# A change to a kernel

A Trainium2 kernel in raw Bass. Each change is traced through the code before it is run; then its result is given, and at the end why.

## The inputs

The reference program's inputs, by name, type and shape:

~~~text
x: float32 [6250, 256]
src: int32 [200000]
dst: int32 [200000]
L0_gnn_W: float32 [3, 256, 256]
L0_gnn_al: float32 [3, 8, 32]
L0_gnn_ar: float32 [3, 8, 32]
L0_gnn_b: float32 [3, 256]
L0_mix_Wq: float32 [256, 256]
L0_mix_Wkv: float32 [512, 256]
L0_mix_Wproj: float32 [256, 256]
L0_mix_bproj: float32 [256]
L0_ffn_gamma: float32 [256]
L0_ffn_beta: float32 [256]
L0_ffn_Wr: float32 [256, 8]
L0_ffn_br: float32 [8]
L0_ffn_W1: float32 [8, 256, 512]
L0_ffn_b1: float32 [8, 512]
L0_ffn_W2: float32 [8, 512, 256]
L0_ffn_b2: float32 [8, 256]
~~~

## The kernel

This version passes the check below. Parts that the changes do not touch are left out, as marked.

~~~python
import numpy as np
import concourse.bass as bass
from concourse import mybir
from contextlib import ExitStack
F32 = mybir.dt.float32
BF16 = mybir.dt.bfloat16
I32 = mybir.dt.int32
U32 = mybir.dt.uint32
ALU = mybir.AluOpType
ACT = mybir.ActivationFunctionType
AX = mybir.AxisListType
P = 128
N = 6250
E = 200000
C = 256
H = 8
D = C // H
LAYERS = 3
NT = -(-N // P)
NP = NT * P
CH = 4
SLOT = CH * P
RING = 4
CELL = 64
CELLS = -(-E // (CELL * P))
EP = CELLS * CELL * P
NO_NODE = 65536
BIG = 4096
EXT = C + 3 * H
MSG = H * (D + 1)
ROW = MSG + 2 * H
UV = 2 * H
EXPERTS = 8
HID = 512
HB = HID // P
# ... lines 36 to 42 stand in the diff
    2 * P + 3 * NT + 1 + 2 * CELLS, 2 * P + 3 * NT + 2 + 2 * CELLS, 3 * P + 3 * NT + 2 + 2 * CELLS,
    4 * P + 3 * NT + 2 + 2 * CELLS)
K_ALL = K_NODE + NT + 1
def constants():
    k = np.zeros((P, K_ALL), np.float32)
    p = np.arange(P)[:, None]
    k[:, K_ID:K_IOTA] = np.eye(P)
    k[:, K_IOTA:K_BASE] = np.arange(P)
# ... lines 51 to 61 left out
def build(nc, a, out):
    es = ExitStack()
    with es:
        def sb(name, shape, dt=F32):
            return es.enter_context(nc.sbuf_tensor(name, shape, dt))
        def sem(name):
            return es.enter_context(nc.semaphore(name))
# ... lines 69 to 73 left out
        ident, iota = kc[:, K_ID:K_IOTA], kc[:, K_IOTA:K_BASE]
        ones = kc[:, K_ONE:K_ONE + P]
        node = kc[:, K_NODE:K_ALL]
        base, valid = kc[:, K_BASE:K_VALID], kc[:, K_VALID:K_CELL]
# ... lines 78 to 84 left out
        w1 = sb("w1", [P, EXPERTS, 2, HID])
        w2 = sb("w2", [P, EXPERTS, HB, C])
        b1 = sb("b1", [P, EXPERTS * HB])
        b2 = sb("b2", [EXPERTS, C])
        wr = sb("wr", [P, 2, EXPERTS])
# ... lines 90 to 92 left out
        uv = sb("uv", [P, NT, UV])
        uvb = sb("uvb", [P, 3, NT + 1, UV], BF16)
        meta = sb("meta", [P, RING, CH, 2], I32)
        dstb = sb("dstb", [P, RING, SLOT], I32)
        gat = sb("gat", [P, RING, CH, ROW])
        dl = sb("dl", [P, CH])
        sel = sb("sel", [P, CH, P])
        selT = sb("selT", [P, CH, P], BF16)
        lg2 = sb("lg2", [P, CH, UV])
        lg = sb("lg", [P, CH, H])
        ex = sb("ex", [P, CH, H])
        msg = sb("msg", [P, CH, MSG])
        zb = sb("zb", [P, MSG], BF16)
        ctl = sb("ctl", [1, NT, 4], I32)
        small = sb("small", [P, 512])
        ismall = sb("ismall", [P, 64], I32)
# ... lines 109 to 114 left out
        xn = sb("xn", [P, 2, C])
        xT = sb("xT", [P, 2, 2, P])
        hrow = sb("hrow", [P, 2, ROW])
        rec = sb("rec", [P, H])
        region = sb("region", [P, 3456])
        dcell = region[:, 0:CELLS * CELL].bitcast(I32).rearrange("p (a b) -> p a b", b=CELL)
        albc = region[:, 1600:1600 + LAYERS * C].rearrange("p (l c) -> p l c", c=C)
# ... lines 122 to 127 stand in the diff
        vx = region[:, 1792:1792 + C + 1]
        ctxm = region[:, 2060:2316].rearrange("p (b n) -> p b n", b=2)
        ksx = region[:, 2316:2572].rearrange("p (b n) -> p b n", b=2)
        qTs = region[:, 2572:2828].rearrange("p (b n) -> p b n", b=2)
        den = region[:, 2828:3084]
        ats = region[:, 3084:3340]
# ... lines 134 to 140 stand in the diff
            return x.rearrange("p (h d) -> p h d", h=H)
        bank = [es.enter_context(nc.psum_tensor(f"bank{i}", [P, 512], F32)) for i in range(8)]
        acc = bank[0]
        uv_p = bank[2]
        tp = bank[3]
        hp = bank[4]
        x_in, k_in, w_in, d_in, late_in = map(sem, ("x_in", "k_in", "w_in", "d_in", "late_in"))
        ext_ready, var_ready, std_ready, flags_ready, flagsT_ready, slots_ready, sums_ready, ctl_ready = map(
            sem, ("ext_ready", "var_ready", "std_ready", "flags_ready", "flagsT_ready", "slots_ready", "sums_ready",
                  "ctl_ready"))
        ctl_out, ctl_in, zeros_ready = sem("ctl_out"), sem("ctl_in"), sem("zeros_ready")
        xn_ready, xn_free, xT_psum, xT_ready = map(sem, ("xn_ready", "xn_free", "xT_psum", "xT_ready"))
# ... lines 153 to 164 stand in the diff
                  "ctx_done", "ctx_ready"))
        qT_in, at_psum, ats_ready, o_psum, o_free = map(sem, ("qT_in", "at_psum", "ats_ready", "o_psum", "o_free"))
        f_var, f_std, f_var2, f_std2 = map(sem, ("f_var", "f_std", "f_var2", "f_std2"))
        f_xn, f_tp, f_xT, f_lg, f_d, f_t, f_w, f_wT_p, f_wT, f_b2, f_h, f_g, f_y, f_yd, f_acc = map(
            sem, ("f_xn", "f_tp", "f_xT", "f_lg", "f_d", "f_t", "f_w", "f_wT_p", "f_wT", "f_b2", "f_h", "f_g",
                  "f_y", "f_yd", "f_acc"))
        f_out = [sem("f_out0"), sem("f_out1")]
        ROWS = [[16 * (NT // 2 + 2), 16 * (NT // 2 + 1)]] + [[16 * (NT + 1), 0]] * (LAYERS - 1)
        LATE = 12
        FRONT, BACK = range(0, CH // 2), range(CH // 2, CH)
        block = es.enter_context(nc.Block())
        def tile_ctl(eng, T):
# ... lines 177 to 182 stand in the diff
        TOTAL_MAX = NT * SLOTS_MAX
        @block.sync
        def _(sp):
            sp.dma_start(dcell, a["dst"].rearrange("(p a b) -> p a b", p=P, b=CELL)).then_inc(d_in, 16)
            sp.dma_start(kc[:], a["consts"]).then_inc(k_in, 16)
            sp.dma_start(res[:], a["x"].rearrange("(t p) c -> p t c", p=P)).then_inc(x_in, 16)
            for l in range(LAYERS):
                sp.dma_start(wext[:, l, :, 0:C], a["W"][l].rearrange("(k p) c -> p k c", p=P)).then_inc(w_in, 16)
            sp.dma_start(albc, a["al"].rearrange("(a l) c -> a l c", a=1).to_broadcast([P, LAYERS, C])).then_inc(w_in, 16)
            sp.dma_start(arbc, a["ar"].rearrange("(a l) c -> a l c", a=1).to_broadcast([P, LAYERS, C])).then_inc(w_in, 16)
            for dst, src in ((b_bc[:], a["b"].rearrange("(a l) c -> a l c", a=1).to_broadcast([P, LAYERS, C])),
# ... lines 194 to 199 left out
                             (w2[:, :, :, :], a["W2"].rearrange("e (k p) c -> p e k c", p=P)),
                             (b1[:], a["b1"]), (b2[:], a["b2"]), (gb[:], a["gb"]),
                             (wr[:], a["Wr"].rearrange("(k p) c -> p k c", p=P))):
                sp.dma_start(dst, src).then_inc(late_in, 16)
            sp.wait_ge(ctl_ready, 1)
            sp.dma_start(ctl_d, ismall[0:NT, 4:8]).then_inc(ctl_out, 16)
            sp.wait_ge(ctl_out, 16)
            sp.dma_start(ctl[:], ctl_d.rearrange("(a t) c -> a t c", a=1)).then_inc(ctl_in, 16)
            sp.wait_ge(ctl_in, 16)
# ... lines 209 to 215 stand in the diff
                                 a["dst"][bass.ds(edge, SLOT)].rearrange("(a e) -> a e", a=1).to_broadcast([P, SLOT])
                                 ).then_inc(dst_in[l], 16)
# ... lines 218 to 223 stand in the diff
                    with sp.Fori(0, n_T) as k:
                        edge = nc.s_assert_within(start + k * SLOT, 0, EP - SLOT,
                                                  skip_runtime_bounds_check_because="a tile's slots end inside the padding")
                        load_slot(edge, before + k)
                rounds = sp.value_load(ctl[0:1, 0:1, 3:4].rearrange("a b c -> a (b c)"), min_val=12, max_val=TOTAL_MAX // RING)
                load_slot(0, rounds * RING + RING)
            for b in range(2):
                sp.sem_inc(f_out[b], 16)
            def store(T, b):
                sp.wait_ge(f_acc, T + 1)
                sp.dma_start(out[bass.ds(T * P, P), :], yacc[:, b, :]).then_inc(f_out[b], 16)
# ... lines 235 to 237 left out
                store(2 * i + 2, 0)
            for b in range(2):
                sp.wait_ge(f_out[b], ROWS[0][b])
        @block.gpsimd
        def _(pool):
            pool.memset(zb[:], 0.0).then_inc(zeros_ready, 1)
            pool.memset(hrow[:], 1.0).then_inc(zeros_ready, 1)
# ... lines 245 to 255 stand in the diff
                def announce(r, turn):
                    pool.wait_ge(slot_in[l][r], 16 * CH * turn)
                    pool.sem_inc(gathered[l], 1)
# ... lines 259 to 277 stand in the diff
        def _(act):
            def row_copy(T, b, l, turn):
                act.wait_ge(row_out[l][b], 16 * turn)
                act.wait_ge(h_done[l], T + 1)
                act.activation(by_head(hrow[:, b, 0:MSG])[:, :, 0:D], hp[:, 0:C].rearrange("p (h d) -> p h d", h=H), ACT.Copy)
                act.activation(hrow[:, b, MSG:ROW], hp[:, C:C + UV], ACT.Copy)
                act.activation(eler[:, bass.ds(T, 1), :].rearrange("p a c -> p (a c)"), hp[:, C:EXT], ACT.Copy).then_inc(hp_free[l], 1)
                act.drain()
                act.dma_start(table[l][bass.ds(T * P, P), :], hrow[:, b, :]).then_inc(row_out[l][b], 16)
            for b in range(2):
                act.sem_inc(row_out[0][b], 16)
                act.sem_inc(xT_out[b], 16)
            act.sem_inc(hp_free[0], 1)
# ... lines 291 to 293 left out
            def first(T, b, turn):
                act.wait_ge(xT_out[b], 16 * turn)
                act.wait_ge(xT_psum, T + 1)
                act.activation(xT[:, b, :, :].rearrange("p a b -> p (a b)"), tp[:, 0:C], ACT.Copy).then_inc(xT_ready, 1)
                act.wait_ge(xT_ready, T + 1)
                act.dma_start(xnT_d[bass.ds(T, 1), :, :].rearrange("a p c -> (a p) c"),
                              xT[:, b, :, :].rearrange("p a b -> p (a b)")).then_inc(xT_out[b], 16)
# ... lines 301 to 307 left out
            for l in range(LAYERS):
                if l + 1 < LAYERS:
                    act.sem_inc(row_out[l + 1][0], 16)
                    act.sem_inc(hp_free[l + 1], 1)
                if l == 0:
                    act.sem_inc(q_out, 16)
                act.wait_ge(ctl_in, 16)
                with act.Fori(0, NT) as T:
                    n_T, before = tile_ctl(act, T)
                    if l == 0:
                        act.dma_start(xnTs.rearrange("p b n -> p (b n)"),
                                      xnT_d[bass.ds(T, 1), :, :].rearrange("a p c -> (a p) c")).then_inc(xnT_in, 16)
                    if l == 1:
                        act.dma_start(qTs.rearrange("p b n -> p (b n)"),
                                      qT_d[bass.ds(T, 1), :, :].rearrange("a p c -> (a p) c")).then_inc(qT_in, 16)
# ... lines 323 to 329 stand in the diff
                        act.activation(vx[:, 0:C], bank[5][:, C:2 * C], ACT.Copy).then_inc(v_ready, 1)
                        act.wait_ge(neg_ready, T + 1)
                        act.activation(epos, neg, ACT.Exp).then_inc(exp_ready, 1)
                        act.wait_ge(kq_ready, T + 1)
                        act.dma_start(qT_d[bass.ds(T, 1), :, :].rearrange("a p c -> (a p) c"), kq[:, C:2 * C]).then_inc(q_out, 16)
                    if l + 1 < LAYERS:
                        act.wait_ge(xoT_psum[l], T + 1)
                        act.activation(xT[:, 0, :, :].rearrange("p a b -> p (a b)"), tp[:, 0:C], ACT.Copy).then_inc(xoT_ready[l], 1)
                        row_copy(T, 0, l + 1, T + 1)
                if l == 0:
                    act.wait_ge(q_out, 16 * (NT + 1))
            act.wait_ge(late_in, 16 * LATE)
            act.wait_ge(f_var, 1)
# ... lines 343 to 364 stand in the diff
            dve.wait_ge(w_in, 16 * (LAYERS + 2))
            hv = hit[:, 0:LAYERS * 2 * C].rearrange("p (l k c) -> p l k c", l=LAYERS, k=2)
            hr = hit[:, 0:LAYERS * 2 * C].rearrange("p (l h d) -> p l h d", l=LAYERS * 2, h=H)
            wflat = wext[:, :, :, :].rearrange("p l k c -> p (l k) c")
            for src, at in ((albc, C), (arbc, C + UV)):
                for l in range(LAYERS):
                    dve_v.tensor_tensor(hv[:, l], wext[:, l, :, 0:C], src[:, l:l + 1, :].to_broadcast([P, 2, C]), ALU.mult)
# ... lines 372 to 374 left out
            dve_v.tensor_scalar(wflat[:, :, C + H:C + UV], wflat[:, :, C:C + H], SLOPE, None, ALU.mult).then_inc(ext_ready, 1)
# ... lines 376 to 385 left out
            def res_tile(T):
                return res[:, bass.ds(T, 1), :].rearrange("p a c -> p (a c)")
# ... lines 388 to 390 left out
            dve_v.tensor_scalar(rstd[:], mv[:, :, 1], EPS, None, ALU.add).then_inc(var_ready, 1)
# ... lines 392 to 413 left out
            dve.sem_inc(flags_ready, 1)
# ... lines 415 to 434 left out
            dve_v.tensor_copy(lf[0:NT, 3:4], ismall[0:NT, 1:2]).then_inc(slots_ready, 1)
# ... lines 436 to 447 left out
            dve_v.tensor_tensor(ismall[0:NT, 5:6], lf[0:NT, 0:1], lf[0:NT, 3:4], ALU.add).then_inc(ctl_ready, 1)
            dve.wait_ge(std_ready, 1)
            dve_v.reciprocal(rstd[:], rstd[:])
            dve.drain()
            def first(T, b):
                dve.wait_ge(xn_free, T + 1)
                dve_v.tensor_scalar(xn[:, b, :], res_tile(T), mv[:, bass.ds(T, 1), 0:1].rearrange("p a b -> p (a b)"),
                                    rstd[:, bass.ds(T, 1)], ALU.subtract, ALU.mult).then_inc(xn_ready, 1)
            first(0, 0)
# ... lines 457 to 462 stand in the diff
                dve_v.tensor_reduce(small[:, H:2 * H], ext[:, 0:H, :], AX.X, ALU.min)
# ... lines 464 to 483 stand in the diff
                c = hit[:, 0:NT * H].rearrange("p (t h) -> p t h", h=H)
                dve_v.tensor_tensor(c, u, v, ALU.max)
                dve.drain()
                dve_v.tensor_tensor(u, er, c, ALU.subtract)
                dve_v.tensor_scalar(v, er, SLOPE, None, ALU.mult)
                dve.drain()
                dve_v.tensor_tensor(v, v, c, ALU.subtract)
                dve.drain()
                flat = uv[:, :, :].rearrange("p t c -> p (t c)")
                rest = hit[:, 1024:1024 + NT * UV]
                part = [uvb[:, i, 0:NT, :].rearrange("p t c -> p (t c)") for i in range(3)]
                dve_v.tensor_copy(part[0], flat)
                dve.drain()
                dve_v.tensor_tensor(rest, flat, part[0], ALU.subtract)
                dve.drain()
                dve_v.tensor_copy(part[1], rest)
# ... lines 500 to 506 stand in the diff
                reference_logits(l)
                dve.drain()
                dve.sem_inc(slot_free[l], RING - 1)
                dve.sem_inc(acc_free[l], 1)
                dve.wait_ge(ctl_in, 16)
                if l == 1:
                    dve.sem_inc(o_free, 1)
# ... lines 514 to 516 left out
                def selectT(n, T):
                    dve.wait_ge(meta_ready[l], n + 1)
                    dve_v.tensor_scalar(selT[:, :, :], dstb[:, bass.ds(n % RING, 1), :].rearrange("p a (e c) -> p (a c) e", c=CH),
                                        node[:, bass.ds(T, 1)], None, ALU.is_equal).then_inc(selT_ready[l], 1)
                def place(n, T):
                    dve.wait_ge(meta_ready[l], n + 1)
                    if not isinstance(n, int):
                        dve.wait_ge(sel_ready[l], CH * n)
                    dve_v.tensor_scalar(dl[:], meta[:, bass.ds(n % RING, 1), :, 1:2].rearrange("p a c w -> p (a c w)"),
                                        base[:, bass.ds(T, 1)], None, ALU.subtract).then_inc(slot_free[l], 1)
                    dve.drain()
                def select(n, chunks):
                    for c in chunks:
                        if not isinstance(n, int):
                            dve.wait_ge(agg_done[l], CH * n + c + 1)
                        dve_v.tensor_scalar(sel[:, c, :], iota, dl[:, c:c + 1], None, ALU.is_equal).then_inc(sel_ready[l], 1)
# ... lines 533 to 535 left out
                dve.sem_inc(agg_done[l], CH)
                with dve.Fori(0, NT) as T:
                    n_T, before = tile_ctl(dve, T)
                    with dve.Fori(0, n_T) as k:
                        n = before + k
                        rows = gat[:, bass.ds(n % RING, 1), :, :].rearrange("p a c w -> p (a c) w")
                        dve.wait_ge(uv_ready[l], n + 1)
                        dve.wait_ge(gathered[l], n + 1)
# ... lines 544 to 546 left out
                        dve_v.tensor_tensor(lg[:], lg2[:, :, 0:H], lg2[:, :, H:UV], ALU.max).then_inc(logit_ready[l], 1)
                        selectT(n + 1, next_tile(T, k, n_T))
                        select(n, BACK)
                        dve.wait_ge(ex_ready[l], n + 1)
                        for c in range(CH):
                            last = dve_v.tensor_tensor(
                                by_head(msg[:, c, :]), by_head(rows[:, c, 0:MSG]),
                                ex[:, c, :].unsqueeze(2).to_broadcast([P, H, D + 1]), ALU.mult).then_inc(msg_ready[l], 1)
# ... lines 555 to 576 left out
                    if l == 0:
# ... lines 578 to 582 left out
                        dve_v.scalar_tensor_tensor(kq[:, C:2 * C], tp[:, C:2 * C], 0.0, epos[:, C:2 * C], ALU.max, ALU.add).then_inc(kq_ready, 1)
                    if l == 1:
# ... lines 585 to 589 left out
                        dve_v.tensor_tensor(ats, bank[5][:, 0:C], den, ALU.mult).then_inc(ats_ready, 1)
                        dve.wait_ge(o_psum, T + 1)
                        dve_v.tensor_tensor(res_tile(T), res_tile(T), bank[6][:, 0:C], ALU.add).then_inc(o_free, 1)
                if l == 0:
# ... lines 594 to 599 left out
                    dve.sem_inc(ctx_ready, 1)
# ... lines 601 to 603 left out
            dve.sem_inc(f_var, 1)
# ... lines 605 to 607 left out
            with dve.Fori(0, NT // 7) as i:
# ... lines 609 to 615 left out
                dve.drain()
                for j in range(7):
                    dve_v.bn_aggr(bag[:, j, :], bst[:, j, :])
                dve.drain()
                dve_v.tensor_copy(mv2[:, bass.ds(7 * i, 7), :], bag[:])
                dve.drain()
            dve_v.tensor_scalar(rstd2[:], mv2[:, :, 1], EPS, None, ALU.add).then_inc(f_var2, 1)
# ... lines 623 to 647 stand in the diff
                dve.drain()
                dve_v.tensor_scalar(wf, iota[:, 0:EXPERTS], i8[:, 0:1], w12[:, 0:1], ALU.is_equal, ALU.mult)
# ... lines 650 to 670 stand in the diff
            pe.wait_ge(flags_ready, 1)
            fl = small[:, 128:128 + 2 * NT].rearrange("p (w t) -> p w t", w=2)
            pe.matmul(tp[0:NT, 0:P], fl[:, 0, :], ident, start=True, stop=True)
            pe.matmul(tp[0:NT, P:2 * P], fl[:, 1, :], ident, start=True, stop=True).then_inc(flagsT_ready, 1)
            pe.wait_ge(slots_ready, 1)
            n_f = small[0:NT, 243:244]
            pe.matmul(tp[0:NT, 256:257], kc[0:NT, K_TRI:K_TRI + NT], n_f, start=True, stop=True)
            pe.matmul(tp[0:NT, 257:258], ones[0:NT, 0:NT], n_f, start=True, stop=True).then_inc(sums_ready, 1)
# ... lines 679 to 681 left out
            pe.sem_inc(xn_free, 2)
            def project(T, l, b, s_before=None):
                pe.wait_ge(hp_free[l], T + 1)
                for k in range(2):
                    last = pe.matmul(hp[:, 0:EXT], xT[:, b, k, :], wext[:, l, k, :], start=(k == 0), stop=(k == 1))
                    if k == 0 and s_before is not None:
                        last.then_inc(s_before, 1)
                last.then_inc(h_done[l], 1)
            def turn_tile(src, s_done):
                pe.transpose(tp[:, 0:P], src[:, 0:P], ident)
                pe.transpose(tp[:, P:2 * P], src[:, P:C], ident).then_inc(s_done, 1)
# ... lines 693 to 697 left out
            pe.wait_ge(xn_ready, 1)
            turn_tile(xn[:, 0, :], xT_psum)
            with pe.Fori(0, NT // 2) as i:
                first(2 * i, 0)
                first(2 * i + 1, 1)
            pe.wait_ge(xT_ready, NT)
            project(NT - 1, 0, 0)
# ... lines 705 to 714 stand in the diff
                        for part in range(3):
                            last = pe.matmul(uv_p[:, c * UV:(c + 1) * UV], selT[:, c, :],
# ... lines 717 to 723 stand in the diff
                    for b in range(2):
                        zeros(bank[6 + b][:, 0:C + 1], True, False)
                prepare(0, 0)
                with pe.Fori(0, NT) as T:
                    n_T, before = tile_ctl(pe, T)
                    pe.wait_ge(acc_free[l], T + 1)
                    zeros(acc[:, 0:MSG], True, False)
                    with pe.Fori(0, n_T) as k:
                        n = before + k
                        prepare(n + 1, next_tile(T, k, n_T))
                        for c in range(CH):
                            pe.wait_ge(sel_ready[l], CH * n + c + 1)
                            pe.wait_ge(msg_ready[l], CH * n + c + 1)
                            pe.matmul(acc[:, 0:MSG], sel[:, c, :], msg[:, c, :], start=False, stop=False).then_inc(agg_done[l], 1)
                    zeros(acc[:, 0:MSG], False, True).then_inc(acc_done[l], 1)
                    if l == 0:
# ... lines 740 to 742 left out
                        for o in range(2):
                            for c in range(2):
                                last = pe.matmul(tp[:, C + o * P:C + (o + 1) * P], wqT[:, c, o * P:(o + 1) * P], xnTs[:, c, :],
                                                 start=(c == 0), stop=(c == 1))
                        last.then_inc(mix_psum, 1)
                    if l == 1:
                        pe.wait_ge(ctx_ready, 1)
                        pe.wait_ge(qT_in, 16 * (T + 1))
                        for b in range(2):
                            pe.matmul(bank[5][:, b * P:(b + 1) * P], ctxm[:, b, :], qTs[:, b, :], start=True, stop=True)
                            last = pe.matmul(bank[5][:, C + b * P:C + (b + 1) * P], ksx[:, b, :], qTs[:, b, :], start=True, stop=True)
                        last.then_inc(at_psum, 1)
                    if l == 0:
                        pe.wait_ge(kq_ready, T + 1)
                        pe.wait_ge(v_ready, T + 1)
                        for b in range(2):
                            last = pe.matmul(bank[6 + b][:, 0:C + 1], kq[:, b * P:(b + 1) * P], vx, start=False, stop=False)
                        last.then_inc(mix_free, 1)
                    if l + 1 < LAYERS:
                        pe.wait_ge(xo_ready[l], T + 1)
                        turn_tile(xn[:, 0, :], xoT_psum[l])
                        pe.wait_ge(xoT_ready[l], T + 1)
                        project(T, l + 1, 0)
                    if l == 1:
                        pe.wait_ge(ats_ready, T + 1)
                        pe.wait_ge(o_free, T + 1)
                        for b in range(2):
                            last = pe.matmul(bank[6][:, 0:C], ats[:, b * P:(b + 1) * P], wpT[:, b, :], start=(b == 0), stop=(b == 1))
                        last.then_inc(o_psum, 1)
# ... lines 772 to 808 stand in the diff
    v = {n: np.asarray(x) for n, x in inputs.items()}
    edges = np.zeros((EP, 2), np.int32)
    edges[:, 1] = NO_NODE
    edges[:E, 0] = v["src"]
    edges[:E, 1] = v["dst"]
    x = np.zeros((NP, C), np.float32)
    x[:N] = v["x"]
# ... lines 816 to 833 left out
~~~

## The check

Each version is built for the chip and then run in the instruction-level simulator with its race detector on. The run must end, and the outputs must be finite and agree with the reference within bounds. A version can fail by a data race, a semaphore race, a deadlock, NaN or inf, wrong values, a read of memory that it has not written, or a refusal by the build. The simulator fills memory that was never written with NaN and refuses most reads of bytes that still belong to an earlier tile.

## Change 1, to the kernel above

~~~diff
--- before.py
+++ after.py
@@ -36,7 +36,8 @@
 SLOPE = 0.2
 LEAK = 0.01
 EPS = 1e-5
-SAFE = 60.0
+R_LOGIT, R_MAX, R_INDEX, R_D, R_T, R_W12, R_W = 0, 8, 16, 24, 28, 32, 40
+SAFE = -1.0
 LOW = -1e30
 K_ID, K_IOTA, K_BASE, K_VALID, K_CELL, K_CINV, K_TRI, K_LAST, K_MASK, K_ONE, K_NODE = (
     0, P, 2 * P, 2 * P + NT + 1, 2 * P + 2 * NT + 1, 2 * P + 2 * NT + 1 + CELLS, 2 * P + 2 * NT + 1 + 2 * CELLS,
@@ -122,6 +123,8 @@
         arbc = region[:, 2400:2400 + LAYERS * C].rearrange("p (l c) -> p l c", c=C)
         hit = gat[:, :, :, :].rearrange("p a b c -> p (a b c)")
         xnTs = region[:, 0:256].rearrange("p (b n) -> p b n", b=2)
+        span_flag = ismall[0:1, 8:9]
+        seg = msg[:, :, :].rearrange("p c m -> p (c m)")[:, 0:H * P].rearrange("p (h n) -> p h n", h=H)
         neg = region[:, 256:768]
         epos = region[:, 768:1280]
         kq = region[:, 1280:1792]
@@ -134,7 +137,7 @@
         zt = region[:, 0:7 * C].rearrange("p (j c) -> p j c", j=7)
         gT = region[:, 0:1024].rearrange("p (s b n) -> p s b n", s=2, b=HB)
         yacc = region[:, 1024:1536].rearrange("p (s c) -> p s c", s=2)
-        rt = region[:, 1536:1700]
+        rt = region[:, 1536:1664].rearrange("p (s c) -> p s c", s=2)
         wT = region[0:EXPERTS, 1700:1828]
         mi8 = region[:, 1830:1838].bitcast(U32)
         def by_head(x):
@@ -153,12 +156,16 @@
         xT_out = [sem("xT_out0"), sem("xT_out1")]
         h_done, hp_free = ([sem(f"{n}{l}") for l in range(LAYERS)] for n in ("h_done", "hp_free"))
         row_out = [[sem(f"row_out{l}_{b}") for b in range(2)] for l in range(LAYERS)]
-        (uvb_ready, extremes, extremesT, spread, spread_done, meta_in, dst_in, slot_taken, meta_ready, gathered, slot_free, sel_ready, selT_ready, uv_ready, logit_ready, ex_ready, msg_ready, agg_done, acc_done, acc_free, xo_ready, xoT_psum,
-         xoT_ready) = (
+        (meta_in, dst_in, meta_ready, gathered, slot_free, sel_ready, selT_ready, uv_ready, logit_ready, ex_ready, msg_ready, agg_done, acc_done, acc_free) = (
             [sem(f"{n}{l}") for l in range(LAYERS)] for n in (
-                "uvb_ready", "extremes", "extremesT", "spread", "spread_done", "meta_in", "dst_in", "slot_taken", "meta_ready", "gathered", "slot_free",
+                "meta_in", "dst_in", "meta_ready", "gathered", "slot_free",
                 "sel_ready", "selT_ready", "uv_ready", "logit_ready", "ex_ready", "msg_ready",
-                "agg_done", "acc_done", "acc_free", "xo_ready", "xoT_psum", "xoT_ready"))
+                "agg_done", "acc_done", "acc_free"))
+        xo_ready, xoT_psum, xoT_ready = ([sem(f"{n}{l}") for l in range(LAYERS - 1)] for n in ("xo_ready", "xoT_psum", "xoT_ready"))
+        seg_free, seg_meta, seg_rows, seg_max, seg_turned = (
+            [sem(f"{n}{l}") for l in range(LAYERS)] for n in ("seg_free", "seg_meta", "seg_rows", "seg_max", "seg_turned"))
+        extremes, extremesT, spread, spread_done, span_ready, uvb_ready, slot_taken, seg_taken = map(
+            sem, ("extremes", "extremesT", "spread", "spread_done", "span_ready", "uvb_ready", "slot_taken", "seg_taken"))
         slot_in = [[sem(f"slot_in{l}_{r}") for r in range(RING)] for l in range(LAYERS)]
         xnT_in, mix_psum, neg_ready, exp_ready, v_ready, kq_ready, mix_free, q_out, ctx_done, ctx_ready = map(
             sem, ("xnT_in", "mix_psum", "neg_ready", "exp_ready", "v_ready", "kq_ready", "mix_free", "q_out",
@@ -177,6 +184,10 @@
             n = eng.value_load(ctl[0:1, bass.ds(T, 1), 1:2].rearrange("a b c -> a (b c)"), min_val=1, max_val=SLOTS_MAX)
             before = eng.value_load(ctl[0:1, bass.ds(T, 1), 2:3].rearrange("a b c -> a (b c)"), min_val=0, max_val=TOTAL_MAX)
             return n, before
+        def exact_asked(eng, l):
+            eng.wait_ge(ctl_in, 16)
+            eng.wait_ge(span_ready, l + 1)
+            return eng.value_load(span_flag, min_val=0, max_val=1)
         def next_tile(T, k, n):
             return nc.s_assert_within(T + (k + 1) // n, 0, NT, skip_runtime_bounds_check_because="k < n")
         SLOTS_MAX = EP // SLOT + RING
@@ -209,7 +220,7 @@
             for l in range(LAYERS):
                 def load_slot(edge, n):
                     sp.wait_ge(slot_free[l], n + 1)
-                    sp.sem_inc(slot_taken[l], 1)
+                    sp.sem_inc(slot_taken, 1)
                     sp.dma_start(meta[:, bass.ds(n % RING, 1), :, :].rearrange("p a c w -> p (a c w)"),
                                  a["edges"][bass.ds(2 * edge, SLOT * 2)].rearrange("(p f) -> p f", p=P)).then_inc(meta_in[l], 16)
                     sp.dma_start(dstb[:, bass.ds(n % RING, 1), :].rearrange("p a e -> p (a e)"),
@@ -218,6 +229,16 @@
                     sp.wait_ge(meta_in[l], 16 * (n + 1))
                     sp.wait_ge(dst_in[l], 16 * (n + 1))
                     sp.sem_inc(meta_ready[l], 1)
+                with sp.If(exact_asked(sp, l) > 0), sp.Fori(0, NT) as T:
+                    n_T, before = tile_ctl(sp, T)
+                    start = sp.value_load(ctl[0:1, bass.ds(T, 1), 0:1].rearrange("a b c -> a (b c)"), min_val=0, max_val=EP)
+                    with sp.Fori(0, n_T) as k:
+                        edge = nc.s_assert_within(start + k * SLOT, 0, EP - SLOT,
+                                                  skip_runtime_bounds_check_because="a tile's slots end inside the padding")
+                        sp.wait_ge(seg_free[l], before + k + 1)
+                        sp.sem_inc(seg_taken, 1)
+                        sp.dma_start(meta[:, 0, :, :].rearrange("p c w -> p (c w)"),
+                                     a["edges"][bass.ds(2 * edge, SLOT * 2)].rearrange("(p f) -> p f", p=P)).then_inc(seg_meta[l], 16)
                 with sp.Fori(0, NT) as T:
                     n_T, before = tile_ctl(sp, T)
                     start = sp.value_load(ctl[0:1, bass.ds(T, 1), 0:1].rearrange("a b c -> a (b c)"), min_val=0, max_val=EP)
@@ -245,11 +266,11 @@
             pool.wait_ge(ctl_in, 16)
             rounds = pool.value_load(ctl[0:1, 0:1, 3:4].rearrange("a b c -> a (b c)"), min_val=12, max_val=TOTAL_MAX // RING)
             for l in range(LAYERS):
-                def gather(n, r):
+                def gather_rows(r, s_done):
                     for c in range(CH):
                         pool.indirect_dma_start(gat[:, r, c, :], None, table[l],
                                                 bass.IndirectOffsetOnAxis(meta[:, r, c, 0:1].bitcast(U32), 0)
-                                                ).then_inc(slot_in[l][r], 16)
+                                                ).then_inc(s_done, 16)
                 def ready(n):
                     pool.wait_ge(slot_free[l], n + 1)
                     pool.wait_ge(meta_ready[l], n + 1)
@@ -259,19 +280,25 @@
                 for b in range(2):
                     if ROWS[l][b]:
                         pool.wait_ge(row_out[l][b], ROWS[l][b])
+                with pool.If(exact_asked(pool, l) > 0), pool.Fori(0, NT) as T:
+                    n_T, before = tile_ctl(pool, T)
+                    with pool.Fori(0, n_T) as k:
+                        pool.wait_ge(seg_meta[l], 16 * (before + k + 1))
+                        pool.sem_inc(seg_taken, 1)
+                        gather_rows(0, seg_rows[l])
                 for n in range(2):
                     ready(n)
-                    gather(n, n)
+                    gather_rows(n, slot_in[l][n])
                 with pool.Fori(0, rounds) as i:
                     for j in range(RING):
                         n = RING * i + 2 + j
                         ready(n)
                         announce(j, i + 1)
-                        gather(n, (2 + j) % RING)
+                        gather_rows((2 + j) % RING, slot_in[l][(2 + j) % RING])
                 for j in range(2):
                     ready(RING * rounds + 2 + j)
                     announce(j, rounds + 1)
-                    gather(RING * rounds + 2 + j, 2 + j)
+                    gather_rows(2 + j, slot_in[l][2 + j])
                 for j in range(2, RING):
                     announce(j, rounds + 1)
         @block.scalar
@@ -323,7 +350,9 @@
                     with act.Fori(0, n_T) as k:
                         n = before + k
                         act.wait_ge(logit_ready[l], n + 1)
-                        act.activation(ex[:], lg[:], ACT.Exp).then_inc(ex_ready[l], 1)
+                        act.activation(ex[:], lg[:], ACT.Relu, scale=-1.0)
+                        act.drain()
+                        act.activation(ex[:], ex[:], ACT.Exp, scale=-1.0).then_inc(ex_ready[l], 1)
                     if l == 0:
                         act.wait_ge(mix_psum, T + 1)
                         act.wait_ge(mix_free, T + 1)
@@ -343,22 +372,39 @@
             act.activation(rstd[:], rstd[:], ACT.Sqrt).then_inc(f_std, 1)
             act.wait_ge(f_var2, 1)
             act.activation(rstd2[:], rstd2[:], ACT.Sqrt).then_inc(f_std2, 1)
-            with act.Fori(0, NT) as T:
+            def gelu(T, e):
+                act.wait_ge(f_h, EXPERTS * T + e + 1)
+                for k in range(HB):
+                    last = act.activation(gT[:, e % 2, k, :], bank[5 + e % 2][:, k * P:(k + 1) * P], ACT.Gelu,
+                                          bias=b1[:, e * HB + k:e * HB + k + 1])
+                last.then_inc(f_g, 1)
+            def to_features(T, b):
                 act.wait_ge(f_tp, T + 1)
                 for c in range(2):
-                    act.activation(xT[:, 0, c, :], tp[:, c * P:(c + 1) * P], ACT.Identity,
+                    act.activation(xT[:, b, c, :], tp[:, c * P:(c + 1) * P], ACT.Identity,
                                    bias=gb[:, 2 + c:3 + c], scale=gb[:, c:c + 1]).then_inc(f_xT, 1)
+            def router_tanh(T, b):
                 act.wait_ge(f_d, T + 1)
-                act.activation(rt[:, 40:41], rt[:, 24:25], ACT.Tanh, scale=0.5).then_inc(f_t, 1)
+                act.activation(rt[:, b, R_T:R_T + 1], rt[:, b, R_D:R_D + 1], ACT.Tanh, scale=0.5).then_inc(f_t, 1)
+            def weights_copy(T):
+                act.wait_ge(f_wT_p, T + 1)
+                act.activation(wT, bank[7][0:EXPERTS, 0:P], ACT.Copy).then_inc(f_wT, 1)
+            def expert_tile(T, b, following):
                 for e in range(EXPERTS):
-                    if e == 1:
-                        act.wait_ge(f_wT_p, T + 1)
-                        act.activation(wT, hp[0:EXPERTS, 128:256], ACT.Copy).then_inc(f_wT, 1)
-                    act.wait_ge(f_h, EXPERTS * T + e + 1)
-                    for k in range(HB):
-                        last = act.activation(gT[:, e % 2, k, :], bank[5 + e % 2][:, k * P:(k + 1) * P], ACT.Gelu,
-                                              bias=b1[:, e * HB + k:e * HB + k + 1])
-                    last.then_inc(f_g, 1)
+                    gelu(T, e)
+                    if following and e == 2:
+                        to_features(T + 1, 1 - b)
+                    if following and e == 5:
+                        router_tanh(T + 1, 1 - b)
+                    if following and e == 6:
+                        weights_copy(T + 1)
+            to_features(0, 0)
+            router_tanh(0, 0)
+            weights_copy(0)
+            with act.Fori(0, NT // 2) as i:
+                expert_tile(2 * i, 0, True)
+                expert_tile(2 * i + 1, 1, True)
+            expert_tile(NT - 1, 0, False)
         @block.vector
         def _(dve):
             dve_v = nc.vector
@@ -457,6 +503,33 @@
             with dve.Fori(0, NT // 2) as i:
                 first(2 * i + 1, 1)
                 first(2 * i + 2, 0)
+            def exact_maxima(l):
+                dve.sem_inc(seg_free[l], 1)
+                with dve.If(exact_asked(dve, l) > 0), dve.Fori(0, NT) as T:
+                    n_T, before = tile_ctl(dve, T)
+                    dve_v.memset(seg, LOW)
+                    with dve.Fori(0, n_T) as k:
+                        dve.wait_ge(seg_rows[l], 16 * CH * (before + k + 1))
+                        dve_v.tensor_scalar(dl[:], meta[:, 0, :, 1:2].rearrange("p c w -> p (c w)"),
+                                            base[:, bass.ds(T, 1)], None, ALU.subtract)
+                        dve.drain()
+                        for c in range(CH):
+                            dve_v.tensor_scalar(sel[:, c, :], iota, dl[:, c:c + 1], LOW, ALU.not_equal, ALU.mult)
+                        dve.drain()
+                        for c in range(CH):
+                            for h in range(H):
+                                dve_v.scalar_tensor_tensor(seg[:, h, :], sel[:, c, :], gat[:, 0, c, MSG + h:MSG + h + 1],
+                                                           seg[:, h, :], ALU.add, ALU.max)
+                            dve.drain()
+                        dve.sem_inc(seg_free[l], 1)
+                    dve.sem_inc(seg_max[l], 1)
+                    dve.wait_ge(seg_turned[l], T + 1)
+                    for b in range(2):
+                        dve_v.tensor_reduce(small[:, 96 + b * H // 2:96 + (b + 1) * H // 2],
+                                            bank[6 + b][:, :].rearrange("p (h e) -> p h e", h=H // 2), AX.X, ALU.max)
+                    dve.drain()
+                    dve_v.tensor_copy(uv[:, bass.ds(T, 1), 0:H].rearrange("p a h -> p (a h)"), small[:, 96:96 + H])
+                    dve.drain()
             def reference_logits(l):
                 ext = eler[:, :, :].rearrange("p t c -> p c t")
                 dve_v.tensor_reduce(small[:, 0:H], ext[:, 0:H, :], AX.X, ALU.max)
@@ -464,20 +537,27 @@
                 dve.drain()
                 dve_v.tensor_scalar(small[:, H:2 * H], small[:, H:2 * H], -1.0, None, ALU.mult)
                 dve.drain()
-                dve.sem_inc(extremes[l], 1)
-                dve.wait_ge(extremesT[l], 1)
+                dve.sem_inc(extremes, 1)
+                dve.wait_ge(extremesT, l + 1)
                 dve_v.tensor_reduce(small[0:2 * H, 16:17], tp[0:2 * H, 0:P], AX.X, ALU.max)
                 dve.drain()
                 dve_v.tensor_scalar(small[0:2 * H, 32:48], ident[0:2 * H, 0:2 * H], small[0:2 * H, 16:17], None, ALU.mult)
                 dve.drain()
-                dve.sem_inc(spread[l], 1)
-                dve.wait_ge(spread_done[l], 1)
+                dve.sem_inc(spread, 1)
+                dve.wait_ge(spread_done, l + 1)
                 dve_v.tensor_copy(small[:, 64:80], tp[:, 0:2 * H])
                 dve.drain()
+                dve_v.tensor_tensor(small[:, 80:80 + H], small[:, 64:64 + H], small[:, 64 + H:80], ALU.add)
+                dve_v.tensor_copy(uv[:, :, 0:H], small[:, 64:64 + H].unsqueeze(1).to_broadcast([P, NT, H]))
+                dve.drain()
+                dve_v.tensor_reduce(small[:, 88:89], small[:, 80:80 + H], AX.X, ALU.max)
+                dve.drain()
+                dve_v.tensor_scalar(span_flag, small[0:1, 88:89], SAFE, None, ALU.is_gt).then_inc(span_ready, 1)
+                exact_maxima(l)
                 er = eler[:, :, 2 * H:3 * H]
                 u, v = uv[:, :, 0:H], uv[:, :, H:UV]
                 hb = [P, NT, H]
-                dve_v.tensor_tensor(u, er, small[:, 64:64 + H].unsqueeze(1).to_broadcast(hb), ALU.add)
+                dve_v.tensor_tensor(u, u, er, ALU.add)
                 dve.drain()
                 dve_v.tensor_scalar(v, u, SLOPE, None, ALU.mult)
                 dve.drain()
@@ -500,7 +580,7 @@
                 dve.drain()
                 dve_v.tensor_tensor(rest, rest, part[1], ALU.subtract)
                 dve.drain()
-                dve_v.tensor_copy(part[2], rest).then_inc(uvb_ready[l], 1)
+                dve_v.tensor_copy(part[2], rest).then_inc(uvb_ready, 1)
             dve_v.memset(uvb[:, :, NT, :], 0.0)
             for l in range(LAYERS):
                 dve.wait_ge(hp_free[l], NT + 1)
@@ -623,25 +703,27 @@
             dve.wait_ge(f_std2, 1)
             dve_v.reciprocal(rstd2[:], rstd2[:])
             dve.drain()
-            def expert_tile(T, b, turn):
-                z = xn[:, 0, :]
+            def normalise(T, b):
+                z = xn[:, b, :]
                 dve_v.tensor_scalar(z, res_tile(T), mv[:, bass.ds(T, 1), 0:1].rearrange("p a b -> p (a b)"),
                                     rstd[:, bass.ds(T, 1)], ALU.subtract, ALU.mult)
                 dve.drain()
                 dve_v.tensor_scalar(z, z, mv2[:, bass.ds(T, 1), 0:1].rearrange("p a b -> p (a b)"),
                                     rstd2[:, bass.ds(T, 1)], ALU.subtract, ALU.mult).then_inc(f_xn, 1)
-                lgt, mx, i8, d, t, w12, wf = (rt[:, 0:8], rt[:, 8:16], rt[:, 16:24], rt[:, 24:25], rt[:, 40:41],
-                                              rt[:, 42:44], rt[:, 48:56])
-                tmp = rt[:, 56:64]
+            def largest_two(T, b):
+                lgt, mx, i8 = (rt[:, b, at:at + 8] for at in (R_LOGIT, R_MAX, R_INDEX))
                 dve.wait_ge(f_lg, T + 1)
                 dve_v.tensor_tensor(lgt, hp[:, 0:EXPERTS], br[:], ALU.add)
                 dve.drain()
                 dve_v.max(mx, lgt)
                 dve.drain()
                 dve_v.max_index(mi8, mx, lgt)
-                dve_v.tensor_tensor(d, mx[:, 0:1], mx[:, 1:2], ALU.subtract).then_inc(f_d, 1)
+                dve_v.tensor_tensor(rt[:, b, R_D:R_D + 1], mx[:, 0:1], mx[:, 1:2], ALU.subtract).then_inc(f_d, 1)
                 dve.drain()
                 dve_v.tensor_copy(i8, mi8)
+            def weights(T, b):
+                i8, t, w12 = rt[:, b, R_INDEX:R_INDEX + 8], rt[:, b, R_T:R_T + 1], rt[:, b, R_W12:R_W12 + 2]
+                wf, tmp = rt[:, b, R_W:R_W + EXPERTS], rt[:, b, R_LOGIT:R_LOGIT + EXPERTS]
                 dve.wait_ge(f_t, T + 1)
                 dve_v.tensor_scalar(w12[:, 0:1], t, 0.5, 0.5, ALU.mult, ALU.add)
                 dve_v.tensor_scalar(w12[:, 1:2], t, -0.5, 0.5, ALU.mult, ALU.add)
@@ -650,21 +732,32 @@
                 dve_v.tensor_scalar(tmp, iota[:, 0:EXPERTS], i8[:, 1:2], w12[:, 1:2], ALU.is_equal, ALU.mult)
                 dve.drain()
                 dve_v.tensor_tensor(wf, wf, tmp, ALU.add).then_inc(f_w, 1)
+            def expert_tile(T, b, turn, following):
+                if following:
+                    dve.wait_ge(f_tp, T + 1)
+                    normalise(T + 1, 1 - b)
                 dve.wait_ge(f_out[b], 16 * turn)
                 dve.wait_ge(f_b2, T + 1)
-                dve_v.tensor_tensor(yacc[:, b, :], res_tile(T), hp[:, 256:512], ALU.add)
+                dve_v.tensor_tensor(yacc[:, b, :], res_tile(T), bank[2][:, 0:C], ALU.add)
                 dve.drain()
                 for e in range(EXPERTS):
                     dve.wait_ge(f_y, EXPERTS * T + e + 1)
-                    last = dve_v.scalar_tensor_tensor(yacc[:, b, :], bank[e % 2][:, 0:C], wf[:, e:e + 1],
-                                                      yacc[:, b, :], ALU.mult, ALU.add).then_inc(f_yd, 1)
-                    dve.drain()
+                    dve_v.scalar_tensor_tensor(yacc[:, b, :], bank[e % 2][:, 0:C], rt[:, b, R_W + e:R_W + e + 1],
+                                               yacc[:, b, :], ALU.mult, ALU.add).then_inc(f_yd, 1)
+                    dve.drain()
+                    if following and e == 3:
+                        largest_two(T + 1, 1 - b)
+                    if following and e == 4:
+                        weights(T + 1, 1 - b)
                 dve.sem_inc(f_acc, 1)
             dve.sem_inc(f_yd, 2)
-            expert_tile(0, 0, 1)
+            normalise(0, 0)
+            largest_two(0, 0)
+            weights(0, 0)
             with dve.Fori(0, NT // 2) as i:
-                expert_tile(2 * i + 1, 1, i + 1)
-                expert_tile(2 * i + 2, 0, i + 2)
+                expert_tile(2 * i, 0, i + 1, True)
+                expert_tile(2 * i + 1, 1, i + 1, True)
+            expert_tile(NT - 1, 0, NT // 2 + 1, False)
         @block.tensor
         def _(pe):
             pe.wait_ge(k_in, 16)
@@ -705,10 +798,10 @@
             def zeros(dst, start, stop):
                 return pe.matmul(dst, zb[:, 0:P], zb[:, 0:dst.shape[1]], start=start, stop=stop)
             for l in range(LAYERS):
-                pe.wait_ge(extremes[l], 1)
-                pe.matmul(tp[0:2 * H, 0:P], small[:, 0:2 * H], ident, start=True, stop=True).then_inc(extremesT[l], 1)
-                pe.wait_ge(spread[l], 1)
-                pe.matmul(tp[:, 0:2 * H], ones[0:2 * H, :], small[0:2 * H, 32:48], start=True, stop=True).then_inc(spread_done[l], 1)
+                pe.wait_ge(extremes, l + 1)
+                pe.matmul(tp[0:2 * H, 0:P], small[:, 0:2 * H], ident, start=True, stop=True).then_inc(extremesT, 1)
+                pe.wait_ge(spread, l + 1)
+                pe.matmul(tp[:, 0:2 * H], ones[0:2 * H, :], small[0:2 * H, 32:48], start=True, stop=True).then_inc(spread_done, 1)
                 def prepare(n, T):
                     pe.wait_ge(selT_ready[l], n + 1)
                     for c in range(CH):
@@ -717,7 +810,12 @@
                                              uvb[:, part, bass.ds(T, 1), :].rearrange("p a b -> p (a b)"),
                                              start=(part == 0), stop=(part == 2))
                     last.then_inc(uv_ready[l], 1)
-                pe.wait_ge(uvb_ready[l], 1)
+                with pe.If(exact_asked(pe, l) > 0), pe.Fori(0, NT) as T:
+                    pe.wait_ge(seg_max[l], T + 1)
+                    for h in range(H):
+                        last = pe.transpose(bank[6 + h // 4][:, (h % 4) * P:(h % 4 + 1) * P], seg[:, h, :], ident)
+                    last.then_inc(seg_turned[l], 1)
+                pe.wait_ge(uvb_ready, l + 1)
                 if l == 0:
                     pe.wait_ge(late_in, 16 * LATE)
                     pe.sem_inc(mix_free, 1)
@@ -772,37 +870,56 @@
                 if l == 0:
                     zeros(bank[6][:, 0:C + 1], False, True)
                     zeros(bank[7][:, 0:C + 1], False, True).then_inc(ctx_done, 1)
-            with pe.Fori(0, NT) as T:
+            def turn_next(T, b):
                 pe.wait_ge(f_xn, T + 1)
-                turn_tile(xn[:, 0, :], f_tp)
+                turn_tile(xn[:, b, :], f_tp)
+            def route(T, b):
                 pe.wait_ge(f_xT, 2 * (T + 1))
                 for c in range(2):
-                    last = pe.matmul(hp[:, 0:EXPERTS], xT[:, 0, c, :], wr[:, c, :], start=(c == 0), stop=(c == 1))
+                    last = pe.matmul(hp[:, 0:EXPERTS], xT[:, b, c, :], wr[:, c, :], start=(c == 0), stop=(c == 1))
                 last.then_inc(f_lg, 1)
-                def up(e):
-                    for k in range(HB):
-                        for c in range(2):
-                            last = pe.matmul(bank[5 + e % 2][:, k * P:(k + 1) * P], w1[:, e, c, k * P:(k + 1) * P],
-                                             xT[:, 0, c, :], start=(c == 0), stop=(c == 1))
-                    last.then_inc(f_h, 1)
-                def down(e):
-                    pe.wait_ge(f_g, EXPERTS * T + e + 1)
-                    pe.wait_ge(f_yd, EXPERTS * T + e + 1)
-                    for k in range(HB):
-                        last = pe.matmul(bank[e % 2][:, 0:C], gT[:, e % 2, k, :], w2[:, e, k, :],
-                                         start=(k == 0), stop=(k == HB - 1))
-                    last.then_inc(f_y, 1)
-                up(0)
-                up(1)
+            def turn_weights(T, b):
                 pe.wait_ge(f_w, T + 1)
-                pe.matmul(hp[0:EXPERTS, P:2 * P], rt[:, 48:48 + EXPERTS], ident, start=True, stop=True).then_inc(f_wT_p, 1)
-                down(0)
+                pe.matmul(bank[7][0:EXPERTS, 0:P], rt[:, b, R_W:R_W + EXPERTS], ident, start=True, stop=True).then_inc(f_wT_p, 1)
+            def down_bias(T):
                 pe.wait_ge(f_wT, T + 1)
-                pe.matmul(hp[:, C:2 * C], wT, b2[:], start=True, stop=True).then_inc(f_b2, 1)
-                for e in range(2, EXPERTS):
-                    up(e)
-                    down(e - 1)
-                down(EXPERTS - 1)
+                pe.matmul(bank[2][:, 0:C], wT, b2[:], start=True, stop=True).then_inc(f_b2, 1)
+            def up(b, e):
+                for k in range(HB):
+                    for c in range(2):
+                        last = pe.matmul(bank[5 + e % 2][:, k * P:(k + 1) * P], w1[:, e, c, k * P:(k + 1) * P],
+                                         xT[:, b, c, :], start=(c == 0), stop=(c == 1))
+                last.then_inc(f_h, 1)
+            def down(T, e):
+                pe.wait_ge(f_g, EXPERTS * T + e + 1)
+                pe.wait_ge(f_yd, EXPERTS * T + e + 1)
+                for k in range(HB):
+                    last = pe.matmul(bank[e % 2][:, 0:C], gT[:, e % 2, k, :], w2[:, e, k, :],
+                                     start=(k == 0), stop=(k == HB - 1))
+                last.then_inc(f_y, 1)
+            def expert_tile(T, b, following):
+                for e in range(EXPERTS):
+                    if e + 1 < EXPERTS:
+                        up(b, e + 1)
+                    elif following:
+                        down_bias(T + 1)
+                        up(1 - b, 0)
+                    down(T, e)
+                    if following and e == 1:
+                        turn_next(T + 1, 1 - b)
+                    if following and e == 3:
+                        route(T + 1, 1 - b)
+                    if following and e == 5:
+                        turn_weights(T + 1, 1 - b)
+            turn_next(0, 0)
+            route(0, 0)
+            up(0, 0)
+            turn_weights(0, 0)
+            down_bias(0)
+            with pe.Fori(0, NT // 2) as i:
+                expert_tile(2 * i, 0, True)
+                expert_tile(2 * i + 1, 1, True)
+            expert_tile(NT - 1, 0, False)
 def kernel(**inputs):
     import concourse.bacc as bacc
     from concourse.bass_utils import run_bass_kernel_spmd
~~~

### Trace

1. Hunks in order.
 - `SAFE = -1.0`, with `R_*` offsets for the router scratch.
 - New views: `span_flag` (ismall column 8) and `seg` over `msg`. `rt` becomes two 64-column halves at region 1536:1664.
 - Semaphores: some per-layer names become single ones waited at `l + 1`, `xo_*` shrink to two layers, and `seg_*` and `span_ready` are new.
 - `exact_asked` reads the flag. SP, Pool, DVE and PE each gain an `If` holding a first pass over the edges, using meta slot 0, gat slot 0, `sel`, `dl`, `seg` and banks 6 and 7.
 - `ex` becomes Relu followed by Exp.
 - The expert phase is pipelined one tile ahead, using both halves of `xn`, `xT` and `rt`, with bank 2 for the bias and bank 7 for the turned weights.

2. Is the flag sound? Column 80+h holds max el plus (−min el), which is at least 0, so `is_gt` SAFE gives 1 on every layer and the exact path always runs. The write carries `.then_inc(span_ready, 1)`, and each reader waits `span_ready >= l + 1`. The write for layer 1 follows every layer 0 load: SP's load precedes its DMA, Pool's its gather, PE's its transposes, and DVE waits on `seg_rows` and `seg_turned`. `ctl_in` follows `ctl_ready`, which DVE signals before the layer loop, so no cycle starts there.

3. First pass, trip 0. DVE increments `seg_free` to 1. SP waits for 1 and loads meta slot 0; `seg_meta` reaches 16. Pool waits 16 and issues four gathers, so `seg_rows` reaches 64. DVE waits 16·4·1 = 64, computes, drains, and increments `seg_free` to 2. SP trip 1 waits for 2. Only one slot is ever in flight, so the four gathers sharing a semaphore are awaited at their full sum. That meets the Trainium skill's DMA rule that only the full count means the data has landed. For about 441 slots the last wait is near 28,200, and increments match it. SP, Pool and DVE use the same `before` and `n_T`, so the counts agree at the last trip.

4. Could SP overwrite meta slot 0 or Pool gat slot 0 while layer l−1 still uses them? Every DVE use precedes `seg_free[l]` and `span_ready`. Pool's trailing gathers (4·rounds to 4·rounds+3) are all awaited by Pool itself through `announce`. DVE waits on `gathered[l]` at `n + 1` for every slot; whether `n` reaches the last of those is in lines left out. DVE's own `c = hit[...]` writes gat in each layer and needs the same ordering. Nothing visible breaks it.
   After the pass, `hit` is rewritten only after the final `seg_rows` wait. The main loads wait on `slot_free`, signalled after `reference_logits` and a drain.

5. DVE hazards inside the pass. `memset(seg, LOW)` and the `dl` write are followed by a drain, then come `sel`, another drain, and eight `scalar_tensor_tensor` writes to disjoint `seg` rows with a drain per chunk. The read-modify-write of `seg` across chunks is therefore fenced. `seg_max` follows the drain of the last trip, because `n_T` is at least 1. The next `memset` follows `seg_turned >= T + 1`. `seg` takes 1024 of the 1056 elements of `msg`, all written before PE reads them.

6. Banks 6 and 7. Each transpose fills 128 columns, four per bank, and DVE reduces after `seg_turned`. The next tile's transposes wait for `seg_max`, which follows drained reads. Do they destroy the layer 0 context held there? In layer 0 they end before `zeros(bank[6 + b]..., True, False)`. In layer 1 they need `seg_max[1]`, signalled by DVE after its layer 0 block, which ends at `dve.sem_inc(ctx_ready, 1)`. Layer 2 follows the last `o_free` instruction. No overlap is found.

7. Arithmetic. `sel` is 0 on a match and −1e30 elsewhere, so `seg[p, h, n]` is the largest el sent to node n by lane p. After the transpose the reduction over 128 lanes gives the node maximum. `MSG + h` is el in `hrow`, and `eler` 2H:3H is er. Then `u = max el + er`, c is its leaky value, and logits are at most 0 up to rounding. A node without edges gets u = −1e30 and c = −2e29, so its uv entry is about 2e29. That is finite in bf16 and is multiplied only by zeros in `selT`, because no edge names that node.
   `Relu(-lg)` then `Exp(-x)` is exp(min(lg, 0)). The drain orders the in-place use. Unselected edges are removed by `sel`. A shift cancels in the softmax.

8. Merged semaphores. `extremes`, `spread` and `uvb_ready` are incremented once per layer by DVE, `extremesT` and `spread_done` once by PE; the waits are `l + 1`. `slot_taken` and `seg_taken` have no printed wait. The per-layer family goes from 69 to 71; adding the printed declarations gives 153, below the 256 that the Trainium skill's overview states. What the builder reserves is not shown.

9. Expert prologue. normalise gives `f_xn` 1, the turn gives `f_tp` 1, features give `f_xT` 2, route gives `f_lg` 1. Then `up(0, 0)` raises `f_h` to 1, DVE gives `f_d`, ACT `f_t`, DVE `f_w`, PE bank 7, ACT `wT`, and PE bank 2 with `f_b2` 1. Each wait is met by an earlier step on another engine. `i8` is copied without a trailing drain, but the drain before `wf` covers it.

10. A middle tile T: is there a cycle? DVE normalises T+1 first; PE turns it after `down(T, 1)`. ACT reads it after gelu 2. PE routes after down 3, and DVE takes the logits after y3. ACT does tanh after gelu 5, which needs only `up(5)` from step 4. DVE computes weights after y4, and PE turns them after down 5, whose `f_yd` wait 8T+6 needs y0 to y3 (initial 2). ACT copies after gelu 6, whose `up(6)` precedes `down(T, 5)`. PE step 7 does `down_bias(T + 1)`. Down 7 needs `f_yd` 8T+8, met by y5. No cycle closes.

11. Reuse in that pipeline.
 - Bank 5/6: `up(e + 1)` follows `down(e - 1)`, which waited for that bank's gelu.
 - `gT`: gelu e waits for `up(e)`, issued after `down(e - 2)`; matmuls complete in program order by the Trainium skill's TensorE page.
 - Bank 2: `down_bias(T + 1)` follows the `f_w` wait, signalled after DVE's drained read for T.
 - Bank 7 and `wT`: rewritten after `f_wT` and after `down_bias(T)` respectively.
 - `tp`: turned again after `route(T)` waited `f_xT`.
 - `rt`: halves alternate; offsets end at 48 of 64, and 1664 stays below `wT` at 1700.

12. Ends. NT = 49, so the loop covers tiles 0 to 47 and tile 48 runs with `following` False. Its `f_out[0]` wait is 16·25: one initial 16 plus 24 stores. The closing SP waits, 416 and 400, equal 26 and 25 increments. The largest `T + 1` is 48, inside `res` and `mv2`.

13. Weighing. No certain fault is found. The riskiest new access is Pool's gather into gat slot 0 over `hit`; `dve.wait_ge(seg_rows[l], 16 * CH * (before + k + 1))` together with `seg_free` closes it inside the pass. The remaining doubt is in the unseen lines at layer ends and the semaphore budget. The forecast is a pass with the exact path taken on all three layers.

Verdict before the run: it passes the check (chance of passing: 77 in 100).

### Result

The version passed the check.

## Why change 1 passed

A near version failed with a data race:

~~~text
RaceCondition: Single-core race (core 0)
READ(ctl) without proper synchronization with prior op WRITE(ctl) that updates ctl_in to 16, but this READ only waited on ctl_in >= 0. The prior op is SDMA packets on HWDGE queue of SP (qSPDynamicHW) engines 0 (#21 on engine 0).
Prior Instruction I-75 :  SP DMACopy wait:S[ctl_out]>=16 out=[dt.int32@ctl_set:[[196, 1], [1, 196]]] in=[dt.int32@ctl_d_set:[[196, 1], [1, 196]]] queue=qSPDynamicHW mode=Copy oob_is_err=True cce_op=AluOpType.bypass single_packet=False ant_dge_precooked=True  update:S[ctl_in]+=16
[cut]
~~~

From that version to this one (the hunks that bear on the fault; 5 others are left out):

~~~diff
--- before.py
+++ after.py
@@ -185,7 +185,8 @@
             before = eng.value_load(ctl[0:1, bass.ds(T, 1), 2:3].rearrange("a b c -> a (b c)"), min_val=0, max_val=TOTAL_MAX)
             return n, before
-        def exact_tiles(eng, l):
+        def exact_asked(eng, l):
+            eng.wait_ge(ctl_in, 16)
             eng.wait_ge(span_ready, l + 1)
-            return eng.value_load(spanflag, min_val=0, max_val=NT)
+            return eng.value_load(span_flag, min_val=0, max_val=1)
         def next_tile(T, k, n):
             return nc.s_assert_within(T + (k + 1) // n, 0, NT, skip_runtime_bounds_check_because="k < n")
@@ -505,5 +506,5 @@
             def exact_maxima(l):
                 dve.sem_inc(seg_free[l], 1)
-                with dve.Fori(0, exact_tiles(dve, l)) as T:
+                with dve.If(exact_asked(dve, l) > 0), dve.Fori(0, NT) as T:
                     n_T, before = tile_ctl(dve, T)
                     dve_v.memset(seg, LOW)
~~~

The likeliest place to break is the first read of `ctl` on the Vector queue. `exact_maxima(l)` runs inside `reference_logits(l)` and calls `tile_ctl(dve, T)`, which loads `ctl`. The kernel before the change had no such read there: its printed `dve.wait_ge(ctl_in, 16)` comes after `reference_logits(l)` and ahead of the main loop's `tile_ctl`. The new, earlier read therefore needs its own wait, and `eng.wait_ge(ctl_in, 16)` in `exact_asked` supplies it.

The near version's `exact_tiles` waited only `span_ready`. That increment comes from the Vector engine itself, so it orders nothing after SP's DMA into `ctl`. The message fits: the read "only waited on ctl_in >= 0" against I-75, which raises `ctl_in` to 16. The printed part, which is cut, does not name the reader. The Vector engine is likely, since SP and Pool have printed `ctl_in` waits ahead of their passes and the tensor engine's new pass does not load `ctl`.

The rule is in the message, and the Trainium skill's DMA page agrees: only the full 16 says the data has landed. The change from `Fori` with a loaded count to `If` does not bear on `ctl`. Whether the near version would read stale bytes on a chip is not run.

The trace in hindsight. The forecast was right. Step 2 comes nearest to the deciding point: it says `ctl_in` follows `ctl_ready`, but uses that only to exclude a cycle. It never asks which engine reads `ctl` before its older wait, and step 13 names the gather into gat slot 0 as riskiest instead. The reuse, counts and expert pipeline were traced soundly. The recounts hold: 69 to 71, 153 in all, 416 and 400, 8T+6 met by y3.

Step 4 left in doubt the Vector engine's order with late gathers. The pass settles that doubt and the semaphore budget for the simulator check. Step 3's 441 slots is an estimate.

To carry over: when a change makes an engine read a DMA-loaded control table earlier than before, check that the new read comes behind a wait on that DMA's full count, on that same engine or on another engine whose later signal it waits for; a wait on a flag which that engine itself raised does not replace it.
